# A change to a kernel

A Trainium2 kernel in raw Bass for eight cores. Each change is traced through the code before it is run; then its result is given, and at the end why.

## The inputs

From the reference program:

~~~python
kernel_name = 'mk_seq_postln_d1_jaxref_1024_c9778b'
def setup_inputs(seed: int = 0):
    np.random.seed(seed)
    _w = jnp.asarray
    def _L0_attn_setup():
        import jax, jax.numpy as jnp
        import numpy as np
        HEADS = 16
        DIM_HEAD = 64
        WINDOW = 128
        LOOK_BACKWARD = 1
        LOOK_FORWARD = 0
        THETA = 10000.0
        PAD_VALUE = -1
        def look_around(x, backward, forward, pad_value, axis):
            w = x.shape[axis]
            size = backward + forward + 1
            pads = [(0, 0)] * x.ndim
            pads[axis] = (backward, forward)
            p = jnp.pad(x, pads, constant_values=pad_value)
            segs = [jax.lax.slice_in_dim(p, s, s + w, axis=axis) for s in range(size)]
            return jnp.concatenate(segs, axis=axis + 1)
        def rotate_half(t):
            t1, t2 = jnp.split(t, 2, axis=-1)
            return jnp.concatenate([-t2, t1], axis=-1)
        key = jax.random.key(seed)
        k1, k2, k3 = jax.random.split(key, 3)
        dim = 1024
        x = jax.random.normal(k1, (4, 4096, dim), dtype=jnp.float32)
        W_qkv = jax.random.normal(k2, (dim, 3 * HEADS * DIM_HEAD), dtype=jnp.float32) * dim ** (-0.5)
        W_out = jax.random.normal(k3, (HEADS * DIM_HEAD, dim), dtype=jnp.float32) * (HEADS * DIM_HEAD) ** (-0.5)
        return {'x': x, 'W_qkv': W_qkv, 'W_out': W_out}
    _L0_attn_in = _L0_attn_setup()
    def _L0_ffn_setup():
        import jax, jax.numpy as jnp
        import numpy as np
        DIM = 1024
        HIDDEN = 3072
        SCALE = 1.0 / 127.0
        def _dequant(w_int, dtype):
            return w_int.astype(dtype) * jnp.asarray(SCALE, dtype)
        key = jax.random.key(seed)
        k_x, k_g, k_u, k_d = jax.random.split(key, 4)
        x = jax.random.normal(k_x, (4, 2048, DIM), dtype=jnp.float32)
        w_gate = jax.random.randint(k_g, (HIDDEN, DIM), -127, 128, dtype=jnp.int32)
        w_up = jax.random.randint(k_u, (HIDDEN, DIM), -127, 128, dtype=jnp.int32)
        w_down = jax.random.randint(k_d, (DIM, HIDDEN), -127, 128, dtype=jnp.int32)
        return {'x': x, 'w_gate': w_gate, 'w_up': w_up, 'w_down': w_down}
    _L0_ffn_in = _L0_ffn_setup()
    _d = {
        "L0_attn_x": _L0_attn_in["x"],
        "L0_attn_W_qkv": _L0_attn_in["W_qkv"],
        "L0_attn_W_out": _L0_attn_in["W_out"],
        "L0_ffn_w_gate": _L0_ffn_in["w_gate"],
        "L0_ffn_w_up": _L0_ffn_in["w_up"],
        "L0_ffn_w_down": _L0_ffn_in["w_down"],
    }
    _x0 = _d["L0_attn_x"]
    _d["L0_attn_x"] = jax.random.normal(jax.random.fold_in(jax.random.key(seed), 1), (16, 2048, 1024), dtype=_x0.dtype)
    del _x0
    return _d
~~~

## The kernel

This version passes the check below. Parts that the changes do not touch are left out, as marked.

~~~python
# ... lines 1 to 5 stand in the diff
from contextlib import ExitStack
F32 = mybir.dt.float32
F16 = mybir.dt.float16
BF16 = mybir.dt.bfloat16
I32 = mybir.dt.int32
AF = mybir.ActivationFunctionType
ALU = mybir.AluOpType
NCORES = 8
B, S, D = 16, 2048, 1024
H, DH, WS = 16, 64, 128
HID = 3072
SEQ_PER_CORE = B // NCORES
TOK = SEQ_PER_CORE * S
TILE = 512
NT = TOK // TILE
TPS = NT // SEQ_PER_CORE
WPT = TILE // WS
DC = D // 128
HC = HID // 128
NPAIR = 8
NQKV = 24
# ... lines 27 to 33 stand in the diff
           4: [(1, 0)], 5: [(1, 1)], 6: [(1, 2)], 7: [(1, 3)]}
FREE_1 = [2, 2, 7, 8, 9, 10, 13, 14]
# ... lines 36 to 42 left out
D_BANK = [6, 7, 6, 7, 6, 7, 6, 7]
QUARTER_BANK = [7, 0]
# ... lines 45 to 53 left out
    return QKV_BANK_1[i] if t == 1 else QKV_BANK[PLACE[i]]
def gu_bank(t, hc):
# ... lines 56 to 63 stand in the diff
    return u // 4, u % 4
def _host_tables():
# ... lines 66 to 72 left out
    i = np.arange(128)[None, :]
    tabs = {
# ... lines 75 to 81 stand in the diff
    consts[:, 1] = 1.0 / 127.0
# ... lines 83 to 88 left out
def build_core_program():
# ... lines 90 to 94 left out
    wo_d = nc.dram_tensor("wo_d", [8, 128, 1024], F32, kind="ExternalInput").ap()
# ... lines 96 to 108 stand in the diff
        wd = sb("wd", [128, HC * 1024], BF16)
        gu = [sb(f"gu{i}", [128, 2048], BF16) for i in range(3)]
        qk = [sb(f"qk{i}", [128, 1024], F16) for i in range(3)]
        h_sb = sb("h_sb", [128, HC * TILE], BF16)
        x16 = sb("x16", [128, DC * TILE], F16)
# ... lines 114 to 118 left out
        pt = [sb(f"pt{i}", [128, 1024], F16) for i in range(2)]
        attn_tm = sb("attn_tm", [128, 1024], F16)
# ... lines 121 to 128 stand in the diff
        ag1 = sb("ag1", [128, 2], F32)
# ... lines 130 to 133 left out
        ps = lambda name, shape: top.enter_context(nc.psum_tensor(name, shape, F32))
        sc = ps("sc", [128, 2048])
        pvb = ps("pvb", [128, 1024])
        dn = ps("dn", [128, 1024])
        def bank(b):
            if b < 4:
                return sc[:, b * 512:(b + 1) * 512]
            if b < 6:
                return pvb[:, (b - 4) * 512:(b - 3) * 512]
            return dn[:, (b - 6) * 512:(b - 5) * 512]
        names = ["const", "tab", "ones", "x16a", "x16b", "x1", "wo", "wd", "xt0_ld2", "xt0_ld3",
                 "qk_mm", "v_mm", "s_mm", "pv_mm", "t_mm", "o_mm", "ty_mm", "g_mm", "u_mm", "d_mm",
# ... lines 146 to 165 stand in the diff
        h16 = h_sb.ap().bitcast(F16)
# ... lines 167 to 174 stand in the diff
                return spare[2 * j - 4]
# ... lines 176 to 191 left out
        def x_of(t, dc):
# ... lines 193 to 222 stand in the diff
        def on_tensor(e):
            def qkv(t, i):
                dst = bank(bank_of(t, i))
# ... lines 226 to 375 left out
            def outp(t, w):
# ... lines 377 to 385 left out
                for half in range(2):
# ... lines 387 to 399 left out
                    for f in range(DC):
                        mm = e.matmul(out=bank(o_bank(t, w, half)), lhsT=attn_fm[:, f * 128:(f + 1) * 128],
# ... lines 402 to 404 left out
            def y_transp(t, w):
                e.wait_ge(G["y"], 4 * t + w + 1)
                if t == 0 and 0 < w < 3:
                    e.wait_ge(G["ty_ev"], w)
                dst = ty_bank(t, w)
# ... lines 410 to 416 stand in the diff
                b0 = gu_bank(t, hc)
                if hc == 0 or w0:
                    if t == NT - 1:
                        e.wait_ge(G["r1"], 8 * t + 6)
                    if t:
                        e.wait_ge(G["y_turn"], 48 * t)
                    if w1 == WPT:
                        e.wait_ge(G["ty_ev"], ty_count(t))
# ... lines 425 to 442 stand in the diff
                                      lhsT=wt[:, part * 1024 + dc * 128:part * 1024 + (dc + 1) * 128],
                                      rhs=y_fm[:, dc * TILE + w0 * 128:dc * TILE + w1 * 128],
# ... lines 445 to 451 stand in the diff
            e.wait_ge(G["v_ev"], 8)
# ... lines 453 to 478 left out
            y_transp(0, 3)
# ... lines 480 to 487 stand in the diff
                    for p in range(NPAIR - 1):
# ... lines 489 to 515 left out
                if t == NT - 1:
# ... lines 517 to 522 left out
                    y_transp(t, 3)
# ... lines 524 to 531 stand in the diff
                qkv(t + 1, ORDER[1])
                outp(t, 3)
                for k in range(2, 5):
                    qkv(t + 1, ORDER[k])
# ... lines 536 to 545 stand in the diff
                if i < 16:
                    j = i // 2
                    e.wait_ge(G["qk_mm"], 16 * t + i + 1)
                    if i % 2 == 0 and t:
                        e.wait_ge(G["rope"], 8 * t + j - 1 if t > 1 else FREE_1[j])
                    e.copy(out=raw_of(t, j)[:, (i % 2) * 512:(i % 2 + 1) * 512], in_=src).then_inc(G["qk_ev"], 1)
                else:
                    w, half = (i - 16) // 2, i % 2
                    e.wait_ge(G["v_mm"], 8 * t + i - 15)
                    e.copy(out=v4[:, 1 + w, 8 * half:8 * half + 8, 0:64],
                           in_=src.rearrange("p (h c) -> p h c", h=8)).then_inc(G["v_ev"], 1)
            def exp(t, u):
                sb0 = (u % 2) * 1024
                e.wait_ge(G["s_mm"], 16 * t + u + 1)
                if unit_of(t, u)[0] == 0 and t % TPS == 0:
                    e.activation(out=pt_of(t, u).rearrange("p (x c) -> p x c", c=256)[:, :, 128:256],
                                 in_=sc[:, sb0:sb0 + 1024].rearrange("p (x c) -> p x c", c=256)[:, :, 128:256],
                                 func=AF.Exp, bias=consts[:, 0:1],
                                 scale=consts[:, 5:6]).then_inc(G["exp"], 1)
# ... lines 565 to 574 left out
            def rstd_1(t, w):
# ... lines 576 to 580 left out
                e.activation(out=rs1[:, 1:2], in_=rs1[:, 0:1], func=AF.Exp,
                             scale=consts[:, 4:5]).then_inc(G["rstd1"], 1)
            def rstd_2(t, w):
                n = 4 * t + w
                e.wait_ge(G["ag2"], n + 1)
                e.activation(out=rs2[:, 0:1], in_=ag2[:, 1:2], func=AF.Ln,
                             bias=consts[:, 3:4]).then_inc(G["ln2"], 1)
                e.wait_ge(G["ln2"], n + 1)
                e.activation(out=rs2[:, 1:2], in_=rs2[:, 0:1], func=AF.Exp,
# ... lines 590 to 601 stand in the diff
                e.copy(out=v4[:, 1 + b // 2, 8 * (b % 2):8 * (b % 2) + 8, 0:64],
                       in_=bank(b).rearrange("p (h c) -> p h c", h=8)).then_inc(G["v_ev"], 1)
# ... lines 604 to 628 left out
            ty_out(0, 3)
# ... lines 630 to 637 stand in the diff
                    exp(t, 2 * p)
# ... lines 639 to 656 left out
                    rstd_2(t - 1, 3)
# ... lines 658 to 667 stand in the diff
            def rope_dst(j):
# ... lines 669 to 672 left out
            def rope_cos(t, j):
                if j == 0:
                    e.wait_ge(G["tab"], 16 * (t + 1))
                e.wait_ge(G["qk_ev"], 16 * t + 2 * j + 2)
                e.tensor_tensor(out=rope_dst(j), in0=raw_of(t, j).rearrange("p (c n) -> p c n", c=2),
                                in1=cosb, op=ALU.mult).then_inc(G["rope_c"], 1)
            def rope_sin(t, j):
                n = 8 * t + j
                rb = rot_of(t, j).rearrange("p (c n) -> p c n", c=2)
                e.wait_ge(*rot_done(t, j))
                e.tensor_tensor(out=rb, in0=rb, in1=sinb, op=ALU.mult).then_inc(G["rope_s"], 1)
                e.wait_ge(G["rope_s"], n + 1)
                e.tensor_tensor(out=rope_dst(j), in0=rope_dst(j), in1=rb, op=ALU.add).then_inc(G["rope"], 1)
# ... lines 686 to 731 left out
            def y_norm(t, w):
                n = 4 * t + w
                e.wait_ge(G["rstd1"], n + 1)
                e.tensor_scalar(out=y_tm[:, w * 1024:(w + 1) * 1024], in0=r1[:], scalar1=ag1[:, 0:1],
                                scalar2=rs1[:, 1:2], op0=ALU.subtract, op1=ALU.mult).then_inc(G["y"], 1)
            def res_2(t, p):
                w, half = p // 2, p % 2
                n = 4 * t + w
                hs = slice(half * 512, (half + 1) * 512)
                if half == 0 and n >= 2:
                    e.wait_ge(out_st[n % 2], 16 * (n // 2))
                e.wait_ge(G["d_mm"], 8 * t + p + 1)
                e.scalar_tensor_tensor(out=r2[n % 2][:, hs], in0=bank(D_BANK[p]), scalar=consts[:, 2:3],
                                       in1=y_tm[:, w * 1024 + half * 512:w * 1024 + (half + 1) * 512],
                                       op0=ALU.mult, op1=ALU.add).then_inc(G["r2"], 1)
                e.wait_ge(G["r2"], 8 * t + p + 1)
                e.bn_stats(out=st2[:, 6 * half:6 * half + 6], in_=r2[n % 2][:, hs]).then_inc(G["bn2"], 1)
# ... lines 749 to 756 left out
            def last_rows():
# ... lines 758 to 770 left out
                for half in range(2):
                    hs = slice(half * 512, (half + 1) * 512)
# ... lines 773 to 779 stand in the diff
                                in1=bank(gu_bank(t, hc) + 1), op=ALU.mult).then_inc(G["h"], 1)
# ... lines 781 to 797 stand in the diff
                rope_sin(0, j)
# ... lines 799 to 824 left out
            for w in range(WPT):
# ... lines 826 to 828 left out
                rope_cos(1, w)
# ... lines 830 to 837 stand in the diff
                    if p % 2 == 0 and p >= 4:
# ... lines 839 to 865 left out
                if nxt:
# ... lines 867 to 876 stand in the diff
                    final(NT - 1, p // 2)
            last_rows()
        def on_gpsimd(e):
            def x16_load(t, k):
                s, c0 = t // TPS, (t % TPS) * TILE
                e.dma_start(out=x16.ap().rearrange("p (c n) -> p c n", c=DC)[:, 4 * k:4 * k + 4, :],
                            in_=x_fm[s, 512 * k:512 * (k + 1), c0:c0 + TILE].rearrange(
                                "(c p) n -> p c n", p=128)).then_inc(G["x16b"] if k else G["x16a"], 16)
            def xt_load(n):
# ... lines 886 to 892 left out
                if n >= 2:
                    e.wait_ge(G["r1"], 2 * (n - 1))
                e.dma_start(out=xt[n % 2][:], in_=x_tm[s, a:b, :]).then_inc(xt_ld[n % 2], 16)
            def qk_load(t, i):
                n = 16 * (t - 2) + i
# ... lines 898 to 916 stand in the diff
            def wv_load(dc):
                e.dma_start(out=wv[:, dc * 1024:(dc + 1) * 1024], in_=wv_d[dc]).then_inc(wv_ld[dc], 16)
# ... lines 919 to 940 left out
            for hc in range(HC):
                if hc < 12:
# ... lines 943 to 992 stand in the diff
                raw, turned = raw_of(t, j), rot_of(t, j)
                done = rot_done(t, j)[0]
                for r0 in (0, 64):
                    e.dma_start(out=turned[r0:r0 + 32, :], in_=raw[r0 + 32:r0 + 64, :]).then_inc(done, 16)
                    e.dma_start(out=turned[r0 + 32:r0 + 64, :], in_=raw[r0:r0 + 32, :]).then_inc(done, 16)
# ... lines 998 to 1012 left out
            def turn_y(t, w):
# ... lines 1014 to 1023 stand in the diff
            for t in range(NT):
                nxt = t + 1 < NT
                if nxt:
                    tab_load(t + 1)
                if t:
# ... lines 1029 to 1039 left out
                    if nxt:
                        store(t - 1, 3)
# ... lines 1042 to 1050 stand in the diff
            for half in range(2):
                e.wait_ge(G["fin"], 4 * NT + half)
                e.dma_start(out=out_tm[s, a:b, half * 512:(half + 1) * 512],
                            in_=r2[1][:, half * 512:(half + 1) * 512]).then_inc(out_st[1], 16)
# ... lines 1055 to 1105 left out
~~~

## The check

Each version is built for the chip and then run in the instruction-level simulator with its race detector on. The run must end, and the outputs must be finite and agree with the reference within bounds. A version can fail by a data race, a semaphore race, a deadlock, NaN or inf, wrong values, a read of memory that it has not written, or a refusal by the build. The simulator fills memory that was never written with NaN and refuses most reads of bytes that still belong to an earlier tile. The race detector takes semaphore waits and drains, with what follows from them, as order. Queue order serves between TensorE's matmuls and transposes, except in the row-tile case below; on another engine it does not order a compute instruction's write after an earlier compute instruction's read, whatever the distance. It also counts as data races, when nothing orders them, two engines on one PSUM bank and 32-partition quadrant, reads included; two matmuls from different row tiles of one tiling mode into one bank and quadrant; and two Pool instructions in which different Q7 cores both read or both write the same 16 partitions, the cores being counted from each operand's start partition. A wait on an engine's compute instruction covers its earlier compute instructions. Most reads of SBUF or PSUM bytes last written under another tensor's name are refused, padding included.

## Change 1, to the kernel above

~~~diff
--- before.py
+++ after.py
@@ -1,5 +1,4 @@
 import numpy as np
-import ml_dtypes
 import concourse.bass as bass
 import concourse.mybir as mybir
 from concourse.bass_utils import run_bass_kernel_spmd
@@ -27,7 +26,37 @@
 LEAD = 7
 ORDER = [0, 1, 2, 16, 17, 18, 19] + list(range(3, 16)) + [20, 21, 22, 23]
 PLACE = {g: k for k, g in enumerate(ORDER)}
-SLOT = {(22 * k) // 16: ORDER[LEAD + k] for k in range(NQKV - LEAD)}
+STD = [24, 12, 0, 0, 0, 0, 0, 4]
+NQ = HC // 4
+PRODUCTS = [7, 6, 2, 1, 5, 3, 4]
+ON_Y = (7, 2, 5)
+OPENS = (7, 6, 2)
+MAKES = [(0, hc) for hc in range(12, 24)] + [(1, hc) for hc in range(12)]
+MADE = {th: p for p, th in enumerate(MAKES)}
+STD_BASE = [sum(STD[:t]) for t in range(NT)]
+QUAD_BASE = [sum(NQ - n // 4 for n in STD[:t]) for t in range(NT)]
+def steps_of(t):
+    return [("h", hc) for hc in range(STD[t])] + [(q, k) for q in range(STD[t] // 4, NQ) for k in range(7)]
+def quad_no(t, q):
+    return QUAD_BASE[t] + q - STD[t] // 4
+GAPS = {t: [(q, k) for q in range(NQ) for k in (0, 2, 5)][:-1] for t in range(2, NT - 1)}
+GAPS[1] = [("h", hc) for hc in (0, 1, 3, 4, 5, 7, 8, 9, 11)] + [(3, 0), (3, 2), (3, 5), (4, 0), (4, 2), (4, 5), (5, 2), (5, 5)]
+AFTER = {t: {g: ORDER[LEAD + k] for k, g in enumerate(GAPS[t])} for t in GAPS}
+AFTER[NT - 1] = {}
+def rope_plan(t):
+    cos, sin, at, now = {}, {}, [], 0
+    for step in steps_of(t):
+        now += 2 if step[0] == "h" else 1
+        at.append(now)
+    steps = steps_of(t)
+    for i, step in enumerate(steps):
+        g = AFTER[t].get(step, 99)
+        if g < 16 and g % 2 == 1:
+            c = next((j for j in range(i, len(steps)) if at[j] >= at[i] + 2), len(steps) - 1)
+            s = next((j for j in range(i, len(steps)) if at[j] >= at[i] + 6), len(steps) - 1)
+            cos.setdefault(steps[c], []).append(g // 2)
+            sin.setdefault(steps[s], []).append(g // 2)
+    return cos, sin
 SLOT_1 = {hc: 12 + hc for hc in range(4)}
 SLOT_1.update({8 + 2 * k: 16 + k for k in range(8)})
 AMONG_0 = {0: [(0, 10), (0, 11)], 1: [(0, 12), (0, 13)], 2: [(0, 14), (0, 15)],
@@ -56,8 +85,6 @@
     if t == NT - 1 and 2 <= hc < 4:
         return 6 if hc == 2 else 4
     return 2 * (hc % 2)
-def slot_of(t):
-    return SLOT if t else SLOT_1
 def unit_of(t, u):
     if t == 0:
         return 2 * (u // 2 % 2) + u % 2, u // 4
@@ -75,7 +102,6 @@
         "cs": np.ascontiguousarray(cs.transpose(1, 0, 2, 3).reshape(TPS, 128, 2 * TILE)).astype(np.float16),
         "mask": np.concatenate([(j >= i), (j <= i)], axis=1).astype(np.float16) * np.float16(65504.0),
         "id16": np.eye(128).astype(np.float16),
-        "idbf": np.eye(128).astype(ml_dtypes.bfloat16),
     }
     consts = np.zeros((128, 8), dtype=np.float32)
     consts[:, 0] = -ESHIFT
@@ -96,13 +122,13 @@
     wgu_d = nc.dram_tensor("wgu_d", [HC, 128, 2048], I32, kind="ExternalInput").ap()
     wd_d = nc.dram_tensor("wd_d", [HC, 128, 1024], I32, kind="ExternalInput").ap()
     out_tm = nc.dram_tensor("out_tm", [SEQ_PER_CORE, S, D], F32, kind="ExternalOutput").ap()
+    form_d = nc.dram_tensor("form_d", [NQ, 7, 128, 2048], BF16).ap()
     cst = {k: nc.inline_tensor(v, "c_" + k).ap() for k, v in _host_tables().items()}
     with ExitStack() as top:
         sb = lambda name, shape, dt: top.enter_context(nc.sbuf_tensor(name, shape, dt))
         consts = sb("consts", [128, 8], F32)
         mask = sb("mask", [128, 256], F16)
         id16 = sb("id16", [128, 128], F16)
-        idbf = sb("idbf", [128, 128], BF16)
         cs = sb("cs", [128, 2 * TILE], F16)
         wv = sb("wv", [128, 8 * 1024], F16)
         wo = sb("wo", [128, 8 * 1024], F16)
@@ -121,8 +147,8 @@
         attn_fm = sb("attn_fm", [128, 1024], F16)
         xt = [sb(f"xt{i}", [128, 1024], F16) for i in range(2)]
         r1 = sb("r1", [128, 1024], F16)
-        y_tm = sb("y_tm", [128, WPT * 1024], BF16)
-        y_fm = sb("y_fm", [128, DC * TILE], BF16)
+        y_tm = sb("y_tm", [128, WPT * 1024], F16)
+        y_fm = sb("y_fm", [128, DC * TILE], F16)
         r2 = [sb(f"r2_{i}", [128, 1024], F32) for i in range(2)]
         recb = sb("recb", [128, 8], F32)
         st1 = sb("st1", [128, 12], F32)
@@ -146,20 +172,24 @@
                  "qk_ev", "v_ev", "exp", "t_ev", "ty_ev", "y_turn", "at_turn0", "at_turn1", "silu", "ln1", "rstd1", "ln2", "rstd2",
                  "rope_c", "rope_s", "rope", "mask", "rec", "nrm", "r1", "bn1", "ag1", "y", "h",
                  "r2", "bn2", "ag2", "fin", "carry"]
-        names += [f"{n}{i}" for n in ("gu_ld", "qk_ld") for i in range(3)]
+        names += [f"m{m}_mm" for m in range(1, 8)]
+        names += ["cp7", "cp2", "cp1", "d21", "d22", "d12", "si2", "si1", "sform", "fA", "fB", "fC"]
+        names += [f"{n}{i}" for n in ("stA", "stB", "stC") for i in range(2)]
+        names += [f"{n}{i}" for n in ("qk_ld", "st36_") for i in range(3)]
+        names += [f"home{i}" for i in range(10)]
         names += [f"{n}{i}" for n in ("rot", "xt_ld", "out_st") for i in range(2)]
         names += [f"q0_ld{i}" for i in range(16)]
         names += [f"g0_ld{i}" for i in range(12)]
-        names += [f"gx{i}" for i in range(6)]
         names += [f"rot0_{i}" for i in range(8)] + [f"wv{i}" for i in range(DC)]
         G = {n: top.enter_context(nc.semaphore("s_" + n)) for n in names}
-        gu_ld = [G[f"gu_ld{i}"] for i in range(3)]
+        home_ld = [G[f"home{i}"] for i in range(10)]
+        m_mm = {m: G[f"m{m}_mm"] for m in range(1, 8)}
         qk_ld = [G[f"qk_ld{i}"] for i in range(3)]
         rot = [G[f"rot{i}"] for i in range(2)]
         xt_ld = [G[f"xt_ld{i}"] for i in range(2)]
         out_st = [G[f"out_st{i}"] for i in range(2)]
         q0_ld = [G[f"q0_ld{i}"] for i in range(16)]
-        a_sb = [pt[i].ap().bitcast(BF16)[:, 0:TILE] for i in range(2)]
+        a_sb = [pt[i].ap().bitcast(F32) for i in range(2)]
         g0_ld = [G[f"g0_ld{i}"] for i in range(12)]
         wv_ld = [G[f"wv{i}"] for i in range(DC)]
         rot0 = [G[f"rot0_{i}"] for i in range(8)]
@@ -167,8 +197,8 @@
         q0_home = [h16[:, i * 1024:(i + 1) * 1024] for i in range(12)]
         q0_home += [gu[i // 2].ap().bitcast(F16)[:, (i % 2) * 1024:(i % 2 + 1) * 1024] for i in range(4)]
         g0_home = [wd[:, i * 2048:(i + 1) * 2048] for i in range(12)]
-        spare = [y_tm.ap().bitcast(F16)[:, i * 1024:(i + 1) * 1024] for i in range(4)]
-        spare += [y_fm.ap().bitcast(F16)[:, i * 1024:(i + 1) * 1024] for i in range(4)]
+        spare = [y_tm[:, i * 1024:(i + 1) * 1024] for i in range(4)]
+        spare += [y_fm[:, i * 1024:(i + 1) * 1024] for i in range(4)]
         spare += [r2[i // 2].ap().bitcast(F16)[:, (i % 2) * 1024:(i % 2 + 1) * 1024] for i in range(4)]
         def raw_of(t, j):
             if t == 0 and j >= 2:
@@ -193,30 +223,54 @@
             if t == 1:
                 return x1_home[dc // 2][:, (dc % 2) * TILE:(dc % 2 + 1) * TILE]
             return x16[:, dc * TILE:(dc + 1) * TILE]
-        gx_home = [x16.ap().bitcast(BF16)[:, i * 2048:(i + 1) * 2048] for i in range(2)]
-        gx_home += [wv.ap().bitcast(BF16)[:, i * 2048:(i + 1) * 2048] for i in range(4)]
+        homes = [gu[i].ap() for i in range(3)] + [r2[0].ap().bitcast(BF16)]
+        homes += [x16.ap().bitcast(BF16)[:, i * 2048:(i + 1) * 2048] for i in range(2)]
+        homes += [wv.ap().bitcast(BF16)[:, i * 2048:(i + 1) * 2048] for i in range(4)]
+        USES, at_home = {}, {}
+        for t in range(NT):
+            cycle = [0, 1, 2, 4, 5, 6, 7, 8, 9, 3] if t == NT - 1 else [0, 1, 2, 3]
+            turn = 0
+            for step in steps_of(t):
+                if (t, step) < (0, ("h", 12)) and t == 0 and step[1] < 12:
+                    continue
+                if step == ("h", 0) or step[0] != "h" and turn == STD[t] and t < NT - 1:
+                    turn = 0
+                home = turn % 3 if step[0] == "h" and t < NT - 1 else cycle[turn % len(cycle)]
+                turn += 1
+                last, nth = at_home.get(home, (None, 0))
+                USES[t, step] = (home, nth + 1, last)
+                at_home[home] = ((t, step), nth + 1)
+        stage_a = [r2[i].ap().bitcast(BF16)[:, 0:1024] for i in range(2)]
+        stage_b = [r2[i].ap().bitcast(BF16)[:, 1024:2048] for i in range(2)]
+        stage_c = [r1.ap().bitcast(BF16)[:, i * 512:(i + 1) * 512] for i in range(2)]
         xt0 = [gu[2].ap().bitcast(F16)[:, i * 1024:(i + 1) * 1024] for i in range(2)]
         k3 = k_sb.ap().rearrange("p (c n) -> p c n", c=DC)
         q3 = q_sb.ap().rearrange("p (c n) -> p c n", c=DC)
         afm3 = attn_fm.ap().rearrange("p (c n) -> p c n", c=DC)
         y3 = y_fm.ap().rearrange("p (c n) -> p c n", c=DC)
+        h3 = h_sb.ap().rearrange("p (c n) -> p c n", c=HC)
+        quarter = lambda ap: ap.rearrange("p (c n) -> p c n", c=4)
+        y_form = {2: y3[:, 0:4, 0:256], 4: y3[:, 4:8, 0:256], 7: y3[:, 4:8, 256:512], 6: y3[:, 0:4, 256:512],
+                  5: quarter(r1.ap()), 1: quarter(r2[1].ap().bitcast(F16)[:, 0:1024]),
+                  3: quarter(r2[1].ap().bitcast(F16)[:, 1024:2048])}
+        chain_x = [bank(0), bank(2)]
+        chain_y = [bank(1), bank(3)]
+        t_a = [pt[0].ap().bitcast(F32), attn_tm.ap().bitcast(F32)]
+        t_b = [pt[1].ap().bitcast(F32), attn_fm.ap().bitcast(F32)]
+        t_c = [xt[0].ap().bitcast(F32), xt[1].ap().bitcast(F32)]
+        halves = lambda ap: ap.rearrange("p (c n) -> p c n", c=2)
         v4 = vhat.ap().rearrange("p (s h c) -> p s h c", s=5, h=H)
         pv3 = pvb.ap().rearrange("p (h c) -> p h c", h=8)
         tr16 = pvb.ap().bitcast(F16)[:, 0:1024]
         tr16_0 = [sc.ap().bitcast(F16)[:, 1024:2048], sc.ap().bitcast(F16)[:, 2048:3072]]
-        trbf = pvb.ap().bitcast(BF16)[:, 1024:2048]
-        trbf0 = sc.ap().bitcast(BF16)[:, 3072:4096]
-        ty_bank = lambda t, w: trbf if t or w == 3 else trbf0
+        tr_y = pvb.ap().bitcast(F16)[:, 1024:2048]
+        tr_y0 = sc.ap().bitcast(F16)[:, 3072:4096]
+        ty_bank = lambda t, w: tr_y if t or w == 3 else tr_y0
         ty_count = lambda t: 4 + t
         t_count = ty_count
         cosb = cs[:, 0:TILE].unsqueeze(1).broadcast_to([128, 2, TILE])
         sinb = cs[:, TILE:2 * TILE].unsqueeze(1).broadcast_to([128, 2, TILE])
         maskb = mask.ap().unsqueeze(1).broadcast_to([128, 4, 256])
-        def ring(n):
-            hc = n - HC * (NT - 1)
-            return n if hc < 0 else HC * (NT - 1) + 3 * (hc // 9) + hc % 9
-        def in_gx(t, hc):
-            return t == NT - 1 and hc % 9 >= 3
         def rows_of(t, w):
             c0 = (t % TPS) * TILE + w * 128
             return t // TPS, c0, c0 + 128
@@ -410,7 +464,7 @@
                 for dc in range(DC):
                     mm = e.transpose(out=dst[:, dc * 128:(dc + 1) * 128],
                                      in_=y_tm[:, w * 1024 + dc * 128:w * 1024 + (dc + 1) * 128],
-                                     identity=idbf[:])
+                                     identity=id16[:])
                 mm.then_inc(G["ty_mm"], 1)
             def gate_up(t, hc, w0=0, w1=WPT):
                 n = 24 * t + hc
@@ -425,18 +479,15 @@
                 elif hc >= 2:
                     if t == NT - 1 and hc == 2:
                         e.wait_ge(G["r1"], 8 * t + 8)
-                    elif t < NT - 1 or hc > 3:
-                        e.wait_ge(G["h"], n - 3 if t == NT - 1 and hc < 6 else n - 1)
+                    elif t < NT - 1:
+                        e.wait_ge(G["h"], n - 1)
                 if n < 12:
                     wt = g0_home[n]
                     e.wait_ge(g0_ld[n], 16)
-                elif in_gx(t, hc):
-                    wt = gx_home[hc % 9 - 3]
-                    e.wait_ge(G[f"gx{hc % 9 - 3}"], 16 * (hc // 9 + 1))
                 else:
-                    r = ring(n)
-                    wt = gu[r % 3]
-                    e.wait_ge(gu_ld[r % 3], 16 * (r // 3 - 3))
+                    home, nth, _ = USES[t, ("h", hc)]
+                    wt = homes[home]
+                    e.wait_ge(home_ld[home], 16 * nth)
                 for part in range(2):
                     for dc in range(DC):
                         mm = e.matmul(out=bank(b0 + part)[:, w0 * 128:w1 * 128],
@@ -445,7 +496,43 @@
                                       start=(dc == 0), stop=(dc == DC - 1))
                     if w1 == WPT:
                         mm.then_inc(G["g_mm"] if part == 0 else G["u_mm"], 1)
-            e.wait_ge(G["const"], 16 * 4)
+            def product(t, q, k):
+                m, g = PRODUCTS[k], quad_no(t, q)
+                first, h0 = q == STD[t] // 4, 24 * t + 4 * q
+                home, nth, _ = USES[t, (q, k)]
+                e.wait_ge(home_ld[home], 16 * nth)
+                if first and m in (6, 1, 5, 3):
+                    e.wait_ge(G["sform"], 4 * (t - 1) + {5: 1, 6: 2, 1: 3, 3: 4}[m])
+                for pair in range(2):
+                    if m == 7:
+                        if not first:
+                            e.wait_ge(G["d22"], 2 * g + pair - 1)
+                        elif STD[t]:
+                            e.wait_ge(G["h"], 24 * t + (1 if t == NT - 1 else STD[t] - 1) + pair)
+                        elif pair == 0:
+                            e.wait_ge(G["y_turn"], 48 * t)
+                            e.wait_ge(G["ty_ev"], ty_count(t))
+                    if m == 6 and not first:
+                        e.wait_ge(G["h"], h0 - 1 + pair)
+                    if m == 2:
+                        e.wait_ge(G["cp7"], 2 * g + pair + 1)
+                    if m == 1:
+                        e.wait_ge(G["d21"], 2 * g + pair + 1)
+                    if m == 5:
+                        e.wait_ge(G["cp2"], 2 * g + pair + 1)
+                    if m == 3:
+                        e.wait_ge(G["cp1"], 2 * g + pair + 1)
+                    if m == 4:
+                        e.wait_ge(G["d12"], 2 * g + pair + 1)
+                    dst = chain_y[pair] if m in ON_Y else chain_x[pair]
+                    for c in range(2):
+                        for dc in range(4):
+                            w0 = (2 * pair + c) * 512 + dc * 128
+                            mm = e.matmul(out=dst[:, c * 256:(c + 1) * 256], lhsT=homes[home][:, w0:w0 + 128],
+                                          rhs=y_form[m][:, dc, :], start=(m in OPENS and c == 0 and dc == 0),
+                                          stop=(dc == 3), skip_group_check=True)
+                    mm.then_inc(m_mm[m], 1)
+            e.wait_ge(G["const"], 16 * 3)
             first_values()
             for i in range(10):
                 qkv(0, i)
@@ -480,8 +567,8 @@
             qkv(1, 11)
             for hc in range(HC):
                 gate_up(0, hc)
-                if hc in slot_of(0):
-                    qkv(1, slot_of(0)[hc])
+                if hc in SLOT_1:
+                    qkv(1, SLOT_1[hc])
             for t in range(1, NT + 1):
                 prev = t - 1
                 if t == NT:
@@ -524,8 +611,10 @@
                     gate_up(t, 2, 0, 3)
                     for hc in range(3):
                         gate_up(t, hc, 3, 4)
-                    for hc in range(3, HC):
-                        gate_up(t, hc)
+                    gate_up(t, 3)
+                    for q in range(1, NQ):
+                        for k in range(7):
+                            product(t, q, k)
                     continue
                 qkv(t + 1, ORDER[0])
                 transp(t, 3)
@@ -536,10 +625,13 @@
                 y_transp(t, 3)
                 for k in range(5, LEAD):
                     qkv(t + 1, ORDER[k])
-                for hc in range(HC):
-                    gate_up(t, hc)
-                    if hc in SLOT:
-                        qkv(t + 1, SLOT[hc])
+                for step in steps_of(t):
+                    if step[0] == "h":
+                        gate_up(t, step[1])
+                    else:
+                        product(t, *step)
+                    if step in AFTER[t]:
+                        qkv(t + 1, AFTER[t][step])
         def on_scalar(e):
             def qkv_out(t, i):
                 src = bank(bank_of(t, i))
@@ -590,12 +682,34 @@
                              scale=consts[:, 4:5]).then_inc(G["rstd2"], 1)
             def silu(t, hc):
                 n = 24 * t + hc
-                e.wait_ge(G["g_mm"], n + 1)
+                e.wait_ge(G["g_mm"], STD_BASE[t] + hc + 1)
                 if n >= 2:
                     e.wait_ge(G["h"], n - 1)
                 e.activation(out=a_sb[hc % 2], in_=bank(gu_bank(t, hc)), func=AF.Silu,
                              scale=consts[:, 1:2]).then_inc(G["silu"], 1)
-            e.wait_ge(G["const"], 16 * 4)
+            def copies(t, q, k):
+                m, g, h0 = PRODUCTS[k], quad_no(t, q), 24 * t + 4 * q
+                for pair in range(2):
+                    if m == 7:
+                        e.wait_ge(G["h"], h0 if q == STD[t] // 4 else h0 - 3 + pair)
+                        e.wait_ge(m_mm[7], 2 * g + pair + 1)
+                        e.copy(out=t_a[pair], in_=chain_y[pair]).then_inc(G["cp7"], 1)
+                    elif m == 2:
+                        e.wait_ge(G["h"], h0 - 1 + pair)
+                        e.wait_ge(m_mm[2], 2 * g + pair + 1)
+                        e.copy(out=t_b[pair], in_=chain_y[pair]).then_inc(G["cp2"], 1)
+                    elif m == 1:
+                        e.wait_ge(m_mm[1], 2 * g + pair + 1)
+                        e.copy(out=t_c[pair], in_=chain_x[pair]).then_inc(G["cp1"], 1)
+                    elif m == 5:
+                        e.wait_ge(G["d22"], 2 * g + pair + 1)
+                        e.activation(out=t_c[pair], in_=t_c[pair], func=AF.Silu,
+                                     scale=consts[:, 1:2]).then_inc(G["si2"], 1)
+                    elif m == 3:
+                        e.wait_ge(G["d12"], 2 * g + pair + 1)
+                        e.activation(out=t_b[pair], in_=t_b[pair], func=AF.Silu,
+                                     scale=consts[:, 1:2]).then_inc(G["si1"], 1)
+            e.wait_ge(G["const"], 16 * 3)
             e.wait_ge(G["ones"], 1)
             for n, b in enumerate(V_BANKS_0):
                 e.wait_ge(G["v_mm"], n + 1)
@@ -630,8 +744,8 @@
             qkv_out(1, 11)
             for hc in range(HC):
                 silu(0, hc)
-                if hc in slot_of(0):
-                    qkv_out(1, slot_of(0)[hc])
+                if hc in SLOT_1:
+                    qkv_out(1, SLOT_1[hc])
             for t in range(1, NT):
                 nxt = t + 1 < NT
                 for p in range(NPAIR):
@@ -658,10 +772,13 @@
                 if nxt:
                     for k in range(4, LEAD):
                         qkv_out(t + 1, ORDER[k])
-                for hc in range(HC):
-                    silu(t, hc)
-                    if nxt and hc in SLOT:
-                        qkv_out(t + 1, SLOT[hc])
+                for step in steps_of(t):
+                    if step[0] == "h":
+                        silu(t, step[1])
+                    else:
+                        copies(t, *step)
+                    if step in AFTER[t]:
+                        qkv_out(t + 1, AFTER[t][step])
             for w in range(WPT):
                 rstd_2(NT - 1, w)
         def on_vector(e):
@@ -773,7 +890,7 @@
                     e.tensor_scalar(out=r2[1][:, hs], in0=r2[1][:, hs], scalar1=ag2[:, 0:1],
                                     scalar2=rs2[:, 1:2], op0=ALU.subtract, op1=ALU.mult).then_inc(G["fin"], 1)
             def h_mul(t, hc):
-                n = 24 * t + hc
+                n = STD_BASE[t] + hc
                 e.wait_ge(G["silu"], n + 1)
                 e.wait_ge(G["u_mm"], n + 1)
                 e.tensor_tensor(out=h_sb[:, hc * TILE:(hc + 1) * TILE], in0=a_sb[hc % 2],
@@ -781,17 +898,86 @@
             def carry():
                 e.tensor_copy(out=k3[:, :, 0:128], in_=k3[:, :, 512:640]).then_inc(G["carry"], 1)
                 e.tensor_copy(out=vhat[:, 0:1040], in_=vhat[:, 4160:5200]).then_inc(G["carry"], 1)
-            def rope_among(t, hc):
-                if t == 1 and hc == 0:
+            def rope_first(hc):
+                if hc == 0:
                     rope_sin(1, 4)
                     rope_cos(1, 5)
-                if t == 1 and hc == 1:
+                if hc == 1:
                     rope_sin(1, 5)
-                one, two = slot_of(t - 1).get(hc - 1, 0), slot_of(t - 1).get(hc - 2, 0)
+                one, two = SLOT_1.get(hc - 1, 0), SLOT_1.get(hc - 2, 0)
                 if one % 2 == 1 and one < 16:
-                    rope_cos(t, one // 2)
+                    rope_cos(1, one // 2)
                 if two % 2 == 1 and two < 16:
-                    rope_sin(t, two // 2)
+                    rope_sin(1, two // 2)
+            def make_forms(t, hc):
+                p = MADE[t, hc]
+                i = p % 2
+                home, nth, _ = USES[t, ("h", hc)]
+                e.wait_ge(home_ld[home], 16 * nth)
+                gate, up = homes[home][:, 0:1024], homes[home][:, 1024:2048]
+                ends = homes[home].rearrange("p (g k n) -> p g k n", g=2, k=2)
+                if p >= 2:
+                    e.wait_ge(G[f"stA{i}"], 16 * (p // 2))
+                    e.wait_ge(G[f"stB{i}"], 16 * (p // 2))
+                    e.wait_ge(G[f"stC{i}"], 16 * (p // 2))
+                if t == 1 and hc < 2:
+                    e.wait_ge(out_st[i], 16 * 2)
+                e.tensor_tensor(out=stage_a[i], in0=up, in1=gate, op=ALU.subtract).then_inc(G["fA"], 1)
+                e.tensor_tensor(out=stage_b[i].rearrange("p (g n) -> p g n", g=2), in0=ends[:, :, 0, :],
+                                in1=ends[:, :, 1, :], op=ALU.add).then_inc(G["fB"], 1)
+                e.tensor_tensor(out=stage_c[i], in0=up[:, 0:512], in1=gate[:, 512:1024],
+                                op=ALU.add).then_inc(G["fC"], 1)
+            def y_forms(t):
+                n = 4 * (t - 1)
+                e.wait_ge(G["y_turn"], 48 * t)
+                e.wait_ge(G["ty_ev"], ty_count(t))
+                if t == 1:
+                    for i in range(2):
+                        e.wait_ge(G[f"stC{i}"], 16 * 12)
+                    e.wait_ge(G["stA1"], 16 * 12)
+                    e.wait_ge(G["stB1"], 16 * 12)
+                if STD[t]:
+                    e.wait_ge(G["u_mm"], STD_BASE[t] + STD[t])
+                e.tensor_tensor(out=y_form[5], in0=y_form[2], in1=y_form[6], op=ALU.add).then_inc(G["sform"], 1)
+                e.wait_ge(G["sform"], n + 1)
+                e.tensor_tensor(out=y_form[6], in0=y_form[7], in1=y_form[6], op=ALU.subtract).then_inc(G["sform"], 1)
+                e.wait_ge(out_st[1], 16 * 2 * t)
+                e.tensor_tensor(out=y_form[1], in0=y_form[5], in1=y_form[7], op=ALU.subtract).then_inc(G["sform"], 1)
+                e.wait_ge(G["sform"], n + 3)
+                e.tensor_tensor(out=y_form[3], in0=y_form[4], in1=y_form[1], op=ALU.subtract).then_inc(G["sform"], 1)
+            def sums(t, q, k):
+                m, g, h0 = PRODUCTS[k], quad_no(t, q), 24 * t + 4 * q
+                for pair in range(2):
+                    n = 2 * g + pair + 1
+                    if m == 6:
+                        e.wait_ge(G["cp7"], n)
+                        e.wait_ge(m_mm[6], n)
+                        e.tensor_tensor(out=t_a[pair], in0=t_a[pair], in1=chain_x[pair],
+                                        op=ALU.subtract).then_inc(G["d21"], 1)
+                    elif m == 5:
+                        e.wait_ge(G["cp1"], n)
+                        e.wait_ge(m_mm[5], n)
+                        e.tensor_tensor(out=t_c[pair], in0=chain_y[pair], in1=t_c[pair],
+                                        op=ALU.subtract).then_inc(G["d22"], 1)
+                    elif m == 3:
+                        e.wait_ge(G["cp2"], n)
+                        e.wait_ge(m_mm[3], n)
+                        e.tensor_tensor(out=t_b[pair], in0=chain_x[pair], in1=t_b[pair],
+                                        op=ALU.subtract).then_inc(G["d12"], 1)
+                if m == 3:
+                    for pair in range(2):
+                        n = 2 * g + pair + 1
+                        e.wait_ge(G["si2"], n)
+                        e.wait_ge(G["d21"], n)
+                        e.tensor_tensor(out=h3[:, 4 * q + 2 * pair:4 * q + 2 * pair + 2, 256:512], in0=halves(t_a[pair]),
+                                        in1=halves(t_c[pair]), op=ALU.mult).then_inc(G["h"], 1)
+                if m == 4:
+                    for pair in range(2):
+                        n = 2 * g + pair + 1
+                        e.wait_ge(G["si1"], n)
+                        e.wait_ge(m_mm[4], n)
+                        e.tensor_tensor(out=h3[:, 4 * q + 2 * pair:4 * q + 2 * pair + 2, 0:256], in0=halves(t_b[pair]),
+                                        in1=halves(chain_x[pair]), op=ALU.mult).then_inc(G["h"], 1)
             e.memset(vhat.ap().rearrange("p (x c) -> p x c", c=65)[:, :, 64:65], 1.0).then_inc(G["ones"], 1)
             for j in range(2):
                 rope_cos(0, j)
@@ -830,8 +1016,10 @@
                 rope_sin(1, w)
             rope_cos(1, 4)
             for hc in range(HC):
+                if (0, hc) in MADE:
+                    make_forms(0, hc)
                 h_mul(0, hc)
-                rope_among(1, hc)
+                rope_first(hc)
             for t in range(1, NT):
                 nxt = t + 1 < NT
                 for p in range(NPAIR):
@@ -867,10 +1055,22 @@
                     rope_sin(t + 1, 0)
                 else:
                     final(t - 1, 3)
-                for hc in range(HC):
-                    h_mul(t, hc)
-                    if nxt:
-                        rope_among(t + 1, hc)
+                if not STD[t]:
+                    y_forms(t)
+                cos, sin = rope_plan(t)
+                for step in steps_of(t):
+                    if step[0] == "h":
+                        if (t, step[1]) in MADE:
+                            make_forms(t, step[1])
+                        h_mul(t, step[1])
+                        if step[1] == STD[t] - 1:
+                            y_forms(t)
+                    else:
+                        sums(t, *step)
+                    for j in cos.get(step, []):
+                        rope_cos(t + 1, j)
+                    for j in sin.get(step, []):
+                        rope_sin(t + 1, j)
             for p in range(NPAIR - 2):
                 res_2(NT - 1, p)
                 if p % 2 == 1:
@@ -898,19 +1098,37 @@
                 if n >= 3:
                     e.wait_ge(G["qk_mm"], 32 + n - 2)
                 e.dma_start(out=qk[n % 3][:], in_=wqk_d[i]).then_inc(qk_ld[n % 3], 16)
-            def gu_load(n):
-                r = ring(n)
-                if n >= 15:
-                    e.wait_ge(G["u_mm"], n - 8 if n > r else n - 2)
-                elif n == 14:
-                    e.wait_ge(G["r1"], 8)
+            def weights(t, step):
+                home, nth, last = USES[t, step]
+                if last is None:
+                    if t == 0:
+                        e.wait_ge(G["r1"] if step[1] == 14 else G["qk_mm"], 8 if step[1] == 14 else 32)
                 else:
-                    e.wait_ge(G["qk_mm"], 32)
-                e.dma_start(out=gu[r % 3][:], in_=wgu_d[n % HC]).then_inc(gu_ld[r % 3], 16)
-            def gx_load(hc):
-                if hc >= 9:
-                    e.wait_ge(G["u_mm"], HC * (NT - 1) + hc - 8)
-                e.dma_start(out=gx_home[hc % 9 - 3], in_=wgu_d[hc]).then_inc(G[f"gx{hc % 9 - 3}"], 16)
+                    t0, step0 = last
+                    if step0[0] == "h":
+                        e.wait_ge(G["u_mm"], STD_BASE[t0] + step0[1] + 1)
+                        if (t0, step0[1]) in MADE:
+                            p = MADE[t0, step0[1]]
+                            e.wait_ge(G["fC"], p + 1)
+                            e.wait_ge(G[f"st36_{p % 3}"], 16 * (p // 3 + 1))
+                    else:
+                        e.wait_ge(m_mm[PRODUCTS[step0[1]]], 2 * quad_no(t0, step0[0]) + 2)
+                if step[0] == "h":
+                    e.dma_start(out=homes[home], in_=wgu_d[step[1]]).then_inc(home_ld[home], 16)
+                    return
+                if t <= 2 and step == steps_of(t)[STD[t]]:
+                    for i in range(2):
+                        e.wait_ge(G[f"stA{i}"], 16 * 6 * t)
+                        e.wait_ge(G[f"stB{i}"], 16 * 6 * t)
+                        e.wait_ge(G[f"stC{i}"], 16 * 6 * t)
+                    for i in range(3):
+                        e.wait_ge(G[f"st36_{i}"], 16 * 4 * t)
+                if home == 3:
+                    e.wait_ge(out_st[0], 16 * 2 * t)
+                    if t == 1:
+                        e.wait_ge(G["stA0"], 16 * 12)
+                        e.wait_ge(G["stB0"], 16 * 12)
+                e.dma_start(out=homes[home], in_=form_d[step[0], PRODUCTS[step[1]] - 1]).then_inc(home_ld[home], 16)
             def wd_load(i):
                 e.wait_ge(G["u_mm"], i // 2 + 1)
                 e.dma_start(out=wd[:, i * 1024:(i + 1) * 1024], in_=wd_d[i]).then_inc(G["wd"], 16)
@@ -943,50 +1161,50 @@
                     wd_load(2 * hc)
                     wd_load(2 * hc + 1)
                 if 3 <= hc < 6:
-                    gu_load(9 + hc)
+                    weights(0, ("h", 9 + hc))
                 elif 12 <= hc < HC - 3:
-                    gu_load(hc + 3)
+                    weights(0, ("h", hc + 3))
             for t in range(1, NT):
                 nxt = t + 1 < NT
+                steps = steps_of(t)
+                for step in steps[:3]:
+                    weights(t, step)
+                e.wait_ge(G["h"], 24 * t)
                 xt_load(4 * t)
-                for i in range(3):
-                    gu_load(24 * t + i)
                 e.wait_ge(G["s_mm"], 16 * t + 1)
                 if not nxt:
                     e.wait_ge(G["qk_mm"], 16 * NT)
                     e.wait_ge(G["v_mm"], 8 * NT)
-                    for i in range(3):
-                        gx_load(3 + i)
+                    for step in steps[3:6]:
+                        weights(t, step)
                     xt_load(4 * t + 1)
                     e.wait_ge(G["at_turn1"], 16 * (3 * (t - 1) + 1))
-                    gx_load(6)
+                    weights(t, steps[6])
                     xt_load(4 * t + 2)
                     e.wait_ge(G["at_turn1"], 16 * (3 * (t - 1) + 2))
-                    gx_load(7)
+                    weights(t, steps[7])
                     xt_load(4 * t + 3)
                     e.wait_ge(G["at_turn1"], 16 * (3 * (t - 1) + 3))
-                    gx_load(8)
-                    for hc in range(9, HC):
-                        if in_gx(t, hc):
-                            gx_load(hc)
-                        else:
-                            gu_load(24 * t + hc)
+                    for step in steps[8:]:
+                        weights(t, step)
                     break
                 xt_load(4 * t + 1)
-                if nxt:
-                    x16_load(t + 1, 0)
-                    x16_load(t + 1, 1)
-                    for i in range(3):
-                        qk_load(t + 1, i)
+                x16_load(t + 1, 0)
+                x16_load(t + 1, 1)
+                for i in range(3):
+                    qk_load(t + 1, i)
                 xt_load(4 * t + 2)
                 xt_load(4 * t + 3)
-                if nxt:
-                    for i in range(3, 6):
-                        qk_load(t + 1, i)
-                for hc in range(HC - 3):
-                    gu_load(24 * t + hc + 3)
-                    if nxt and SLOT.get(hc, NQKV) + 3 < 16:
-                        qk_load(t + 1, SLOT[hc] + 3)
+                for i in range(3, 6):
+                    qk_load(t + 1, i)
+                ahead = 3 if STD[t] else 4
+                if ahead == 4:
+                    weights(t, steps[3])
+                for i, step in enumerate(steps):
+                    if i + ahead < len(steps):
+                        weights(t, steps[i + ahead])
+                    if step in AFTER[t] and AFTER[t][step] + 3 < 16:
+                        qk_load(t + 1, AFTER[t][step] + 3)
         def on_sync(e):
             def rotate(t, j):
                 e.wait_ge(G["qk_ev"], 16 * t + 2 * j + 2)
@@ -1014,10 +1232,23 @@
                 e.wait_ge(G["y"], 4 * t + w + 1)
                 e.dma_start(out=y3[:, :, w * 128:(w + 1) * 128], in_=y_tm[:, w * 1024:(w + 1) * 1024],
                             transpose=True).then_inc(G["y_turn"], 16)
+            def store_forms(t, hc):
+                p = MADE[t, hc]
+                i, q, cols = p % 2, hc // 4, slice(hc % 4 * 512, (hc % 4 + 1) * 512)
+                home, nth, _ = USES[t, ("h", hc)]
+                two = lambda ap: ap.rearrange("p (f n) -> p f n", f=2)
+                into = lambda a, b: form_d[q, a - 1:b:b - a, :, cols].rearrange("f p n -> p f n")
+                e.wait_ge(home_ld[home], 16 * nth)
+                e.dma_start(out=into(3, 6), in_=two(homes[home][:, 512:1536])).then_inc(G[f"st36_{p % 3}"], 16)
+                e.wait_ge(G["fA"], p + 1)
+                e.dma_start(out=into(2, 4), in_=two(stage_a[i])).then_inc(G[f"stA{i}"], 16)
+                e.wait_ge(G["fB"], p + 1)
+                e.dma_start(out=into(5, 7), in_=two(stage_b[i])).then_inc(G[f"stB{i}"], 16)
+                e.wait_ge(G["fC"], p + 1)
+                e.dma_start(out=form_d[q, 0, :, cols], in_=stage_c[i]).then_inc(G[f"stC{i}"], 16)
             e.dma_start(out=consts[:], in_=cst["consts"]).then_inc(G["const"], 16)
             e.dma_start(out=mask[:], in_=cst["mask"]).then_inc(G["const"], 16)
             e.dma_start(out=id16[:], in_=cst["id16"]).then_inc(G["const"], 16)
-            e.dma_start(out=idbf[:], in_=cst["idbf"]).then_inc(G["const"], 16)
             tab_load(0)
             for j in range(8):
                 rotate(0, j)
@@ -1042,9 +1273,19 @@
                     turn_y(t, 2)
                     if not nxt:
                         store(t - 1, 3)
-                if nxt:
+                if t == 0:
                     for j in range(8):
                         rotate(t + 1, j)
+                    for hc in range(12, HC):
+                        store_forms(0, hc)
+                elif nxt:
+                    rotate(t + 1, 0)
+                    for step in steps_of(t):
+                        if step[0] == "h":
+                            store_forms(t, step[1])
+                        g = AFTER[t].get(step, 99)
+                        if g < 16 and g % 2 == 1:
+                            rotate(t + 1, g // 2)
             for w in range(WPT - 1):
                 store(NT - 1, w)
             s, a, b = rows_of(NT - 1, WPT - 1)
~~~

### Trace

1. Hunks in order.
- Header: `idbf` goes. `STD`, `steps_of`, `GAPS`, `AFTER` and `rope_plan` replace `SLOT`.
- DRAM: new `form_d` [6,7,128,2048] BF16.
- SBUF: `y_tm` and `y_fm` become F16. `a_sb` becomes an F32 view of all of `pt`.
- Semaphores: `home0..9`, `m1_mm..m7_mm`, `cp*`, `d*`, `si*`, `sform`, `fA..fC`, `stA..stC`, `st36_*` replace `gu_ld` and `gx`.
- Views: `homes`, `USES`, `stage_*` on r2/r1, `y_form`, `chain_x/y` on banks 0 to 3, `t_a/t_b/t_c` on pt, attn_tm, attn_fm, xt.
- TensorE: `product`. ScalarE: `copies`. VectorE: `make_forms`, `y_forms`, `sums`. Pool: `weights`. SP: `store_forms` and moved rotates.

2. Algebra. Let A11, A12 be the gate K-halves, A21, A22 the up K-halves, B11 to B22 the y quarters. Stored forms: 1=A21+A12, 2=A21-A11, 3=A12, 4=A22-A12, 5=A11+A12, 6=A21, 7=A21+A22. y forms: 1=B11+B12-B22, 2=B11, 3=B21-B11-B12+B22, 4=B21, 5=B11+B12, 6=B22-B12, 7=B22.
- P7-P6 = A21B12+A22B22, up right.
- (P2+P5)-(P6+P1) = A11B12+A12B22, gate right.
- (P6+P1+P3)-P2 = A11B11+A12B21, gate left.
- P6+P1+P3+P4 = A21B11+A22B21, up left.
`sums` multiplies silu(t_c) by t_a and silu(t_b) by chain_x, so each half is right. Integer sums reach 254, exact in BF16.

3. Form storage. `form_d[q, a - 1:b:b - a]` gives indices 2,5 / 1,3 / 4,6 and index 0: all seven. Columns `hc % 4 * 512` match `w0 = (2 * pair + c) * 512 + dc * 128`.

4. PSUM bits. `start` is set only for m in (7, 6, 2), c=0, dc=0. The Trainium skill says a first matmul clears the bits of its whole bank and a later one overwrites where the bit is clear. Hence c=1 overwrites on dc=0 and accumulates later; products 1, 3, 4 add on chain_x and 5 on chain_y. Each pair has its own banks, (0,1) and (2,3).

5. Do readers and TensorE meet in one bank? m2 waits cp7, m5 waits cp2, m1 waits d21, m3 waits cp1, m4 waits d12. The next quad's m7 waits `d22` 2g+pair-1, the preceding quad's same pair; m6 waits `h` h0-1+pair, the left multiply of that pair. At t=7, m7 waits h 169 and 170, freeing banks 1 and 3 after hc=0 and 1; hc=2,3 use bank groups 6 and 4.

6. Temporaries. A quad raises h right0, right1, left0, left1. t_a[pair] is last read at h0-3+pair, which cp7 waits; t_b[pair] at h0-1+pair, which cp2 waits. For the first quad after h steps, cp7 waits h0 (36 at t=1, 172 at t=7), covering `a_sb` on pt. t_c is rewritten by cp1 after m1, which follows d21 on VectorE, itself behind the old right multiply. xt reloads follow `e.wait_ge(G["h"], 24 * t)`.

7. y_forms. `y_form[6]` is overwritten in place: its reader, the form-5 op, is covered by sform n+1, and gate_up's reads at t=1 by u_mm 24+12=36, at t=7 by 40. Form 3 waits n+3. r2[1] waits out_st[1] 32t, and at t=1 stA1 and stB1 at 192; r1 waits stC0 and stC1 at 192. Twelve stores of 16 each give 192.

8. Does `make_forms(1, 0)` write stage_c in r1 while y_norm(1,3) may still read r1? Queue order on VectorE would not suffice. The tile's preceding block ends in `rope_sin(t + 1, 0)`, which waits rope_s on VectorE's own later instruction; that covers the earlier read if y_norm precedes it in the omitted lines. r2 at t=1 waits out_st 32.

9. Homes. t=0 uses homes 0,1,2 from hc=12. t=1's twelve h steps use the same three; products restart at home 0 with cycle 0..3. The reset fires again when turn reaches 12, but 12 is a multiple of 4, so nothing moves. t=7 takes 0,1,2,4 for h, then 5..9, 3. `weights` waits the previous user's u_mm, or 2*quad_no+2 of its product, plus fC and st36 for MADE homes. Case p=9 (0,21) to p=12 (1,0): both are on st36_0 and home 0, waiting 64, so no later store fills the count early. stA's 96 is also safe, since p=12 writes stage 0 only after 96. Homes 4 to 9 load after qk_mm 128 and v_mm 64; home 3 after out_st[0] 32t.

10. First use of forms. (3,0) at t=1 waits stA, stB, stC 96 and st36 64, the twelve forms of t=0. (0,0) at t=2 waits 192 and 128, all 24. Pool's later loads follow these waits.

11. Deadlock by rope? ScalarE at g=2j waits rope(j-2). For t=2, g=3 at step 0 puts sin at step 6, before the gap three on (step 7). At t=1: g=3 gives h3 against g=6 at h4; g=9 gives h11 against g=12 at (3,0); g=11 gives sin at (3,5), the same step as g=14. There VectorE needs only si2 and d21 before rope_sin(5), none later than ScalarE's wait. SP rotates 5 after h11's stores, which need only the home's load and VectorE's forms. Gap counts are 17 for both plans, equal to 24-7. rot-buffer reuse stays tied to qk_ev.

12. Counters. h rises 4 per quad, 24 per tile; g_mm, u_mm and silu use STD_BASE 0, 24, 36, 36..36. Moving the const wait to 48 matches three loads.

13. Operands. y transposes use F16 data, id16 and an F16 output view. gate_up and product mix BF16 weights with F16 y; the Trainium skill does not say this is barred for two 2-byte dtypes. VectorE reads one PSUM operand per instruction in `sums`.

14. Does the down projection wait per chunk? Right halves now finish before left halves, so a wait of 24t+hc+1 would be too weak for left tokens in the last quad. Those lines are left out. Score waits that protect pt also lie there: banks 0 and 2 free at 24t-1 and 24t, as the old banks did.

15. No fault appears in the printed lines. The riskiest new access is the in-place rewrite of y_form[6] in y_fm, closed by the sform n+1 and u_mm waits; the omitted down-projection wait and mixed dtypes remain doubts. The forecast is a pass.

Verdict before the run: it passes the check (chance of passing: 73 in 100).

### Result

The version failed with a data race.

~~~text
RaceCondition: Single-core race (core 0)
WRITE(r2_0) without proper synchronization with prior op READ(r2_0) that updates s_stA0 to 96, but this WRITE only waited on s_stA0 >= 80. The prior op is SDMA packets on HWDGE queue of SP (qSPDynamicHW) engines 0,1,2,3,4,5,6,7,8,9,10,11,12,13,14,15 (#110 on engine 0).
Prior Instruction I-18899 :  SP DMACopy out=[dt.bfloat16@form_d_set+9438208:[[2048, 128], [524288, 2], [1, 512]]] in=[dt.bfloat16@r2_0_set:[[2048, 128], [512, 2], [1, 512]]] queue=qSPDynamicHW mode=Copy oob_is_err=True cce_op=AluOpType.bypass single_packet=False ant_dge_precooked=True  update:S[s_stA0]+=16
Current Instruction I-14687 : DVE TensorScalarPtr out=[dt.float32@r2_0_set:[[1024, 128], [1, 512]]] in=[dt.float32@dn_set:[[1024, 128], [1, 512]], dt.float32@consts_set+2:[[8, 128], [1, 1]], dt.float16@y_tm_set:[[4096, 128], [1, 512]]] op0=AluOpType.mult reverse0=False op1=AluOpType.add reverse1=False apply_transpose=False is_tensor_scalar_addr=False is_scalar_tensor_tensor=True is_tensor_tensor_scan=False negate_second_output=False  update:S[s_r2]++1
~~~

## Trying a fix

The message names both sides. The DMA's output offset 9438208 is form_d q=5, form 2, column 1024, so it is hc=22, p=10, reading `stage_a[0]` in r2[0] and raising stA0 to 96. The DVE write takes bank 6 and y_tm column 0, so it is res_2(0, 0). VectorE's last wait on stA0 is that of `make_forms(0, 22)`, `16 * (p // 2)` = 80. res_2 adds an out_st wait only from n=2, because r2 used to be idle before n=0. The change's stages ended that. Six stores per parity make 96. r2[0] needs stA0 and stB0 at 96, r2[1] needs stA1 and stB1, and r1, likely rewritten early in tile 1, may need stC0 and stC1. Waiting once for all six after tile 0's form loop covers every writer. After tile 1, `y_forms` waits for 192 on all but stA0 and stB0, which the home 3 load covers through d_mm.

~~~diff
--- before.py
+++ after.py
@@ -1021,4 +1021,8 @@
                 h_mul(0, hc)
                 rope_first(hc)
+            for i in range(2):
+                e.wait_ge(G[f"stA{i}"], 16 * 6)
+                e.wait_ge(G[f"stB{i}"], 16 * 6)
+                e.wait_ge(G[f"stC{i}"], 16 * 6)
             for t in range(1, NT):
                 nxt = t + 1 < NT
~~~

VectorE now starts tile 1 only after all twelve stores of each staged kind have landed, so r2 and r1 are free. SP issues those stores before any work of tile 1, and they need only loads and sums already issued, so no cycle forms. Later increments follow make_forms of tile 1, behind these waits. The remaining risk is a hidden second fault in tile 1 or later: r1 readers before stage_c, the left-out down projection waits, or rounding. Chance of passing: 77 in 100.

The patched version passed the check.

The run confirms the missing waits; the patched version was not run on a chip. The patch cures the race but orders more than needed: r2[1] and r1 are waited for before `res_2(0, 0)`. The stC waits rest on left-out lines. "r2 used to be idle" is false: `raw_of(0, 6)` is `spare[8]`, in r2[0]. "Before any work of tile 1" is false too: `rotate(1, j)` precedes the stores. Nor does VectorE start tile 1 only after the new waits: `rope_cos(1, w)` and `rope_first(hc)` precede them.

## Why change 1 failed

The check's rule decides: a compute engine's write needs a wait that covers the earlier read of those bytes by SP's DMA. The Trainium skill's DMA page likewise says that only the full count means a DMA is done. Before the change SP's rotates also read `r2` in tile 0, but `rope_sin` waits on `rot_done`, so n = 0 and n = 1 needed no `out_st` wait. A chip could store overwritten bytes into `form_d` (not run).

The trace in hindsight. No step visited `res_2`, although its write to `r2` and the waits before that write are printed. Step 9 came closest: "stA's 96 is also safe, since p=12 writes stage 0 only after 96." That holds, but it looks only at p = 12 as a writer of stage 0. Between the forms p = 10 and p = 12 VectorE also runs `res_2` for tile 0, which writes `r2[0]` and `r2[1]`.

Step 7 checked `stA1` and `stB1` only for `y_forms`, and step 8 noted only the `out_st` wait of `make_forms` at t = 1. Step 15 therefore wrongly said that no fault appears in the printed lines, and named the wrong access as riskiest. Step 11's "needs only si2 and d21" also leaves out the waits of `sums` on `cp2` and `m_mm[3]` at that step, which did no harm.

Setting `stage_a = [r2[i].ap().bitcast(BF16)[:, 0:1024] for i in range(2)]` beside `if half == 0 and n >= 2` would have shown that the first two `r2` rows have no such wait. The 192 of step 7 and the 96 of step 9 hold as counts.

To carry over. When a change lends an existing buffer to new DMA reads, list every old writer of that buffer and check that each of its writes is ordered after the new reads that come before it, its first trips included. A guard such as `n >= 2` that was right while every earlier read of the buffer was already ordered may no longer be.
